# Routing run two groups ahead: routing products moved into spare columns of the conv banks, HOTT double-buffered, and the per-group schedule of VectorE, ScalarE and TensorE rearranged

A Trainium2 kernel in raw Bass, reviewed for correctness before it was run.

## The reference

~~~python
import numpy as np
import jax
import jax.numpy as jnp
def _softmax(x, axis=-1):
    return jax.nn.softmax(x, axis=axis)
def _gelu(x):
    return jax.nn.gelu(x, approximate=True)
def _silu(x):
    return jax.nn.silu(x)
def _sigmoid(x):
    return jax.nn.sigmoid(x)
def _layernorm(x, axis=-1, eps=1e-05):
    m = jnp.mean(x, axis=axis, keepdims=True)
    v = jnp.var(x, axis=axis, keepdims=True)
    return (x - m) / jnp.sqrt(v + eps)
def _scatter_add(tgt, idx, src, axis=0):
    return tgt.at[idx].add(src)
def _segment_sum(src, seg, n):
    return jax.ops.segment_sum(src, seg, n)
kernel_name = 'mk_conv_preact_d1_conv_nchw64_r2_faa51e'
def setup_inputs(seed: int=0):
    np.random.seed(seed)
    _w = jnp.asarray
    def _rec_inputs():
        import jax
        import jax.numpy as jnp
        _gk = jax.random.key(seed)
        x = 7.22e-05 + 1 * jax.random.normal(jax.random.fold_in(_gk, 1), (32, 32, 32, 32), jnp.float32)
        return x
    x = _rec_inputs()
    def _L0_conv_setup():
        import jax, jax.numpy as jnp
        import numpy as np
        PS = 8
        E = 8
        def patchify(x, ps):
            B, C, h, w = x.shape
            nv, nh = (h // ps, w // ps)
            xp = jnp.pad(x, ((0, 0), (0, 0), (1, 1), (1, 1)))
            k = ps + 2
            iv = jnp.arange(nv)[:, None] * ps + jnp.arange(k)[None, :]
            ih = jnp.arange(nh)[:, None] * ps + jnp.arange(k)[None, :]
            win = xp[:, :, iv[:, None, :, None], ih[None, :, None, :]]
            return win.reshape(B * nv * nh, C, k, k)
        def unpatchify(y, h, w, ps):
            y = y[:, :, 1:-1, 1:-1]
            nv, nh = (h // ps, w // ps)
            C = y.shape[1]
            p = y.reshape(-1, C, nv * nh, ps * ps)
            B = p.shape[0]
            p = p.transpose(0, 1, 3, 2)
            p = p.reshape(B, C, ps, ps, nv, nh)
            p = p.transpose(0, 1, 4, 2, 5, 3)
            return p.reshape(B, C, h, w)
        key = jax.random.key(seed)
        k1, k2, k3 = jax.random.split(key, 3)
        C = 32
        x = jax.random.normal(k1, (32, C, 32, 32), dtype=jnp.float32)
        Wg = jax.random.normal(k2, (C, E), dtype=jnp.float32) * 0.05
        bg = jnp.zeros((E,), dtype=jnp.float32)
        Wexp = jax.random.normal(k3, (E, C, C, 3, 3), dtype=jnp.float32) * 0.05
        bexp = jnp.zeros((E, C), dtype=jnp.float32)
        return {'x': x, 'Wg': Wg, 'bg': bg, 'Wexp': Wexp, 'bexp': bexp}
    _L0_conv_all = _L0_conv_setup()
    _L0_conv_in = {k: v for k, v in _L0_conv_all.items() if k in ('Wg', 'bg', 'Wexp', 'bexp')}
    del _L0_conv_all
    return {'x': x, 'L0_conv_Wg': _L0_conv_in['Wg'], 'L0_conv_bg': _L0_conv_in['bg'], 'L0_conv_Wexp': _L0_conv_in['Wexp'], 'L0_conv_bexp': _L0_conv_in['bexp']}
def reference(x, L0_conv_Wg, L0_conv_bg, L0_conv_Wexp, L0_conv_bexp):
    import jax
    import jax.numpy as jnp
    def _L0_conv_ref(x, Wg, bg, Wexp, bexp):
        import jax, jax.numpy as jnp
        import numpy as np
        PS = 8
        E = 8
        def patchify(x, ps):
            B, C, h, w = x.shape
            nv, nh = (h // ps, w // ps)
            xp = jnp.pad(x, ((0, 0), (0, 0), (1, 1), (1, 1)))
            k = ps + 2
            iv = jnp.arange(nv)[:, None] * ps + jnp.arange(k)[None, :]
            ih = jnp.arange(nh)[:, None] * ps + jnp.arange(k)[None, :]
            win = xp[:, :, iv[:, None, :, None], ih[None, :, None, :]]
            return win.reshape(B * nv * nh, C, k, k)
        def unpatchify(y, h, w, ps):
            y = y[:, :, 1:-1, 1:-1]
            nv, nh = (h // ps, w // ps)
            C = y.shape[1]
            p = y.reshape(-1, C, nv * nh, ps * ps)
            B = p.shape[0]
            p = p.transpose(0, 1, 3, 2)
            p = p.reshape(B, C, ps, ps, nv, nh)
            p = p.transpose(0, 1, 4, 2, 5, 3)
            return p.reshape(B, C, h, w)
        B, C, H, W = x.shape
        v_pad = PS - H % PS
        h_pad = PS - W % PS
        x = jnp.pad(x, ((0, 0), (0, 0), (0, v_pad), (0, h_pad)))
        h, w = (x.shape[2], x.shape[3])
        patched = patchify(x, PS)
        feat = patched.mean(axis=(2, 3))
        logits = feat @ Wg + bg
        probs = jax.nn.softmax(logits, axis=-1)
        routing = jax.nn.one_hot(jnp.argmax(logits, axis=-1), E, dtype=probs.dtype) * probs
        def expert(w_, b_):
            y = jax.lax.conv_general_dilated(patched, w_, (1, 1), 'SAME', dimension_numbers=('NCHW', 'OIHW', 'NCHW'))
            return jax.nn.relu(y + b_[None, :, None, None])
        outs = jax.vmap(expert)(Wexp, bexp)
        combined = jnp.einsum('ne,encij->ncij', routing, outs)
        y = unpatchify(combined, h, w, PS)
        return y[:, :, :H, :W]
    def _gn(v, G=32, eps=1e-05):
        B_, C_, H_, W_ = v.shape
        g = v.reshape(B_, G, C_ // G, H_, W_)
        m = jnp.mean(g, axis=(2, 3, 4), keepdims=True)
        s = jnp.var(g, axis=(2, 3, 4), keepdims=True)
        return ((g - m) / jnp.sqrt(s + eps)).reshape(v.shape)
    def _ln_c(v, eps=1e-06):
        m = jnp.mean(v, axis=1, keepdims=True)
        s = jnp.var(v, axis=1, keepdims=True)
        return (v - m) / jnp.sqrt(s + eps)
    def _ln_t(v, eps=1e-05):
        m = jnp.mean(v, axis=-1, keepdims=True)
        s = jnp.var(v, axis=-1, keepdims=True)
        return (v - m) / jnp.sqrt(s + eps)
    def _to_tokens(v):
        B_, C_, H_, W_ = v.shape
        return v.reshape(B_, C_, H_ * W_).transpose(0, 2, 1)
    def _from_tokens(t, like):
        B_, C_, H_, W_ = like.shape
        return t.transpose(0, 2, 1).reshape(B_, C_, H_, W_)
    x = x + _L0_conv_ref(_gn(x), L0_conv_Wg, L0_conv_bg, L0_conv_Wexp, L0_conv_bexp)
    return x
_drawn_inputs = setup_inputs
def setup_inputs(seed=0):
    import zlib
    import numpy as np
    out = dict(_drawn_inputs(seed))
    spreads = {'L0_conv_bg': (0.0, 0.1), 'L0_conv_bexp': (0.0, 0.8)}
    factors = {}
    for name, (base, spread) in spreads.items():
        noise = np.random.default_rng([zlib.crc32(name.encode()), seed]).standard_normal(out[name].shape)
        drawn = base * np.exp(spread * noise) if base else spread * noise
        out[name] = jnp.asarray(drawn.astype(out[name].dtype))
    for name, factor in factors.items():
        out[name] = (out[name] * factor).astype(out[name].dtype)
    return out
~~~

## The kernel before

This version passed the check below.

~~~python
from contextlib import ExitStack
import concourse.bass as bass
from concourse import mybir
B, C, H, W = 32, 32, 32, 32
E, TAPS, PS = 8, 3, 8
NB = 5
NP = NB * NB
KEEP = H // PS
GI, GROUPS = 4, B // 4
GN = GI * NP
PIX = PS * PS
WIN = PS + 2
PITCH = NB * PS + 2
KROWS = PS * WIN
KC = TAPS * C + 1
KP = KC + 1
KW = 128
NW = TAPS * C
WG = C // 16
PARTS = 3
LOT, LOTS = NB, NP // NB
CH = 5
CHUNKS = [(t, min(CH, NW - t)) for t in range(0, NW, CH)]
NCH = len(CHUNKS)
NCB = 4
XB = 4
SQ = 32
HALF = H * W // 2
C_ID, C_BG, C_CODE, C_OWNED, C_OWN, C_SPAN, C_END = 0, 64, 72, 200, 400, 656, 912
ROUTING_AT = ({11: "logits", 14: "select"}, {1: "logits", 5: "select"})
CHUNKS_AT = ((15, 16, 17, 18, 19, 20, 21, 22, 23, 24), (6, 8, 10, 12, 14, 16, 17, 19, 21, 22))
EARLY = 2
PART_LOTS = ((0, EARLY), (EARLY, LOTS))
READS = 2 * GI
LATE_AT = {4: 2, 6: 3, 8: 4}
WARM_UP = (8, 4)
FULL_ROWS = KEEP * PS + 1
def group_order(g):
    has_next, steady = g + 1 < GROUPS, min(g, 1)
    chunks = [("chunk", c) for c in range(NCH)] if has_next else []
    order = []
    for n in range(NP):
        order.append(("conv", n))
        if n in ROUTING_AT[steady] and has_next:
            order.append((ROUTING_AT[steady][n],))
        if n in CHUNKS_AT[steady]:
            order += chunks[:2]
            chunks = chunks[2:]
    return order + chunks
def build(nc, x, gates, weights, consts, ones, out):
    fp32, bf16 = mybir.dt.float32, mybir.dt.bfloat16
    ALU, ACT, AX = mybir.AluOpType, mybir.ActivationFunctionType, mybir.AxisListType
    with ExitStack() as ctx:
        def sb(name, shape, dt=fp32):
            return ctx.enter_context(nc.sbuf_tensor(name, shape, dt))
        def bank(name, banks=1):
            return ctx.enter_context(nc.psum_tensor(name, [128, 512 * banks], fp32))
        def sem(name):
            return ctx.enter_context(nc.semaphore(name))
        XG = [sb(f"XG{u}", [128, GN, KROWS]) for u in range(2)]
        WS = [sb(f"WS{u}", [128, NW, GN]) for u in range(2)]
        XT = [sb(f"XT{i}", [128, H * W]) for i in range(XB)]
        XN = sb("XN", [128, PITCH * PITCH])
        WIND = sb("WIND", [128, NP * WIN * WIN])
        YT = sb("YT", [128, 2, NP * C])
        BLK = sb("BLK", [128, H * W])
        WPF = sb("WPF", [128, NW * KP + KW - KP], bf16)
        CONST = sb("CONST", [128, C_END])
        GATE = sb("GATE", [128, 2 * E * NP])
        STATS = sb("STATS", [128, 12])
        MV = sb("MV", [128, 2])
        VAR, LN, ROOT, RSTD, NEWT = (sb(n, [128, 1]) for n in ("VAR", "LN", "ROOT", "RSTD", "NEWT"))
        SUMS = sb("SUMS", [128, NP])
        ROWS = sb("ROWS", [128, PITCH, NB])
        SHARE = sb("SHARE", [128, 2 * E])
        LOGIT, LMINUS, LEXP, LCODE = (sb(n, [128, E]) for n in ("LOGIT", "LMINUS", "LEXP", "LCODE"))
        LMAX, LSUM, LPICK, PROB = (sb(n, [128, 1]) for n in ("LMAX", "LSUM", "LPICK", "PROB"))
        HOT = sb("HOT", [128, 128], bf16)
        HOTT = sb("HOTT", [128, GN], bf16)
        PTWO = sb("PTWO", [128, 2])
        PBM = [sb(f"PBM{i}", [128, KEEP * W]) for i in range(2)]
        def wide(co, kx):
            at = (co * TAPS + kx) * KP
            return WPF[:, at:at + KW]
        IDB = CONST[:].bitcast(bf16)[:, 2 * C_ID:2 * C_ID + 128]
        BG = CONST[0:GN, C_BG:C_BG + E]
        WROW = WG * TAPS * KP
        spare = XG[1][:].rearrange("p n k -> p (n k)")
        W0 = spare[:, 0:WROW]
        WPART = spare[:, 1024:1024 + PARTS * WROW // 2].bitcast(bf16).rearrange("p (t f) -> p t f", t=PARTS)
        conv_bank = [bank(f"conv_bank{i}") for i in range(NCB)]
        chunk_bank = [bank(f"chunk_bank{i}") for i in range(NCB)]
        windows_dram = [nc.dram_tensor(f"windows{u}", (GI * C * NP, WIN * WIN), fp32).ap() for u in range(2)]
        x_loaded = [sem(f"x_loaded{i}") for i in range(XB)]
        w_loaded, const_loaded, gate_loaded = sem("w_loaded"), sem("const_loaded"), sem("gate_loaded")
        half_loaded = [sem(f"half_loaded{h}") for h in range(2)]
        rest_ready, part_ready, wp_loaded = sem("rest_ready"), sem("part_ready"), sem("wp_loaded")
        wind_zeroed, pads_set, wp_zeroed = sem("wind_zeroed"), sem("pads_set"), sem("wp_zeroed")
        ones_set = [sem(f"ones_set{u}") for u in range(2)]
        chain = sem("chain")
        var_ready, ln_done, root_ready = sem("var_ready"), sem("ln_done"), sem("root_ready")
        normalised = sem("normalised")
        strip_ready, windows_ready, windows_written = sem("strip_ready"), sem("windows_ready"), sem("windows_written")
        share_ready = sem("share_ready")
        early_filled, late_filled = sem("early_filled"), sem("late_filled")
        part_loaded = [[sem(f"part_loaded{u}_{part}") for part in range(2)] for u in range(2)]
        logits_done = sem("logits_done")
        centred, exp_done = sem("centred"), sem("exp_done")
        onehot_ready, select_done, select_copied = sem("onehot_ready"), sem("select_done"), sem("select_copied")
        prob_ready, prob_done, prob_copied = sem("prob_ready"), sem("prob_done"), sem("prob_copied")
        chunk_done, chunk_copied, chunk_copied_dve = sem("chunk_done"), sem("chunk_copied"), sem("chunk_copied_dve")
        conv_done, lot_turned = sem("conv_done"), sem("lot_turned")
        out_ready, out_stored = sem("out_ready"), sem("out_stored")
        x_rows = x.rearrange("(g b) c h w -> g (b c) (h w)", b=GI)
        out_rows = out.rearrange("(g b) c h w -> g (b c) (h w)", b=GI)
        def middle_tap(u, lot):
            first, middle, third = (XG[u][ky * C:(ky + 1) * C].rearrange("p (b n) k -> p b n k", b=GI)
                                    [:, :, lot * LOT:(lot + 1) * LOT] for ky in range(TAPS))
            return [(middle[:, :, :, 0:KROWS - WIN], first[:, :, :, WIN:KROWS]),
                    (middle[:, :, :, KROWS - WIN:KROWS], third[:, :, :, KROWS - 2 * WIN:KROWS - WIN])]
        def copied(g, c):
            if g > 0:
                return chunk_copied, NCH // 2 + (g - 1) * NCH + c + 1
            return (chunk_copied_dve if c % 2 else chunk_copied), c // 2 + 1
        def x_arrived(g):
            return x_loaded[g % XB], 16 * (g // XB + (g % XB > 0))
        def windows_copied(g):
            return (windows_ready, g) if g > 0 else (strip_ready, KEEP)
        def writes_done(g):
            return 16 * (KEEP + g)
        def weights_of(g, c):
            t, n = CHUNKS[c]
            return WS[g % 2][0:KC, t:t + n, :], chunk_bank[c % NCB][0:KC, 0:n * GN].rearrange("p (t n) -> p t n", n=GN)
        def window_copies():
            area, row = WIN * WIN, NP * WIN * WIN
            copies = [(bass.AP(WIND, KEEP * area, [[row, 128], [NB * area, KEEP], [WIN, WIN]]),
                       bass.AP(XN, KEEP * PS, [[PITCH * PITCH, 128], [PS * PITCH, KEEP], [PITCH, WIN]])),
                      (bass.AP(WIND, KEEP * NB * area, [[row, 128], [area, NB], [1, WIN]]),
                       bass.AP(XN, KEEP * PS * PITCH, [[PITCH * PITCH, 128], [PS, NB], [1, WIN]]))]
            copies += [(bass.AP(WIND, v * NB * area, [[row, 128], [area, KEEP], [WIN, WIN], [1, WIN]]),
                        bass.AP(XN, v * PS * PITCH, [[PITCH * PITCH, 128], [PS, KEEP], [PITCH, WIN], [1, WIN]]))
                       for v in range(KEEP)]
            return copies
        block = ctx.enter_context(nc.Block())
        @block.sync
        def _(sp):
            def load_x(g):
                sp.dma_start(XT[g % XB][:], x_rows[g]).then_inc(x_loaded[g % XB], 16)
            def write_windows(g):
                u = g % 2
                sp.wait_ge(*windows_copied(g))
                if g > 1:
                    for part in range(2):
                        sp.wait_ge(part_loaded[u][part], 16 * READS * (g // 2))
                sp.dma_start(windows_dram[u].rearrange("(p k) w -> p (k w)", k=NP), WIND[:]
                             ).then_inc(windows_written, 16)
            def write_strip(v):
                last = NP if v == KEEP - 1 else (v + 1) * NB
                sp.wait_ge(strip_ready, v + 1)
                sp.dma_start(windows_dram[0].rearrange("(p k) w -> p k w", k=NP)[:, v * NB:last, :],
                             WIND[:, v * NB * WIN * WIN:last * WIN * WIN].rearrange("p (k w) -> p k w", w=WIN * WIN)
                             ).then_inc(windows_written, 16)
            def read_patches(g):
                u = g % 2
                sp.wait_ge(windows_written, writes_done(g))
                for part, (lo, hi) in enumerate(PART_LOTS):
                    if g > 1:
                        sp.wait_ge(conv_done, LOTS * (g - 2) + hi)
                    for b in range(GI):
                        some = slice(b * NP + lo * LOT, b * NP + hi * LOT)
                        for ky in (0, 2):
                            sp.dma_start(XG[u][ky * C:(ky + 1) * C, some],
                                         windows_dram[u].rearrange("(n j) w -> j n w", j=C)
                                         [:, some, ky * WIN:ky * WIN + KROWS]
                                         ).then_inc(part_loaded[u][part], 16)
            def stores(g):
                for q in range(2):
                    sp.wait_ge(out_ready, g * 2 + q + 1)
                    sp.dma_start(out_rows[g][:, q * HALF:(q + 1) * HALF],
                                 XT[g % XB][:, q * HALF:(q + 1) * HALF]).then_inc(out_stored, 16)
            def spread(part):
                sp.wait_ge(part_ready, part + 1)
                if part == 0:
                    sp.wait_ge(wp_zeroed, 1)
                sp.dma_start(WPF[part * E:(part + 1) * E, 0:NW * KP],
                             WPART[:, part, :]).then_inc(wp_loaded, 16)
            def set_ones(u):
                sp.dma_start(XG[u][TAPS * C:KC].rearrange("p n k -> p (n k)"), ones).then_inc(ones_set[u], 16)
            for h in range(2):
                sp.dma_start(XT[0][:, h * HALF:(h + 1) * HALF],
                             x_rows[0][:, h * HALF:(h + 1) * HALF]).then_inc(half_loaded[h], 16)
            set_ones(0)
            spread(0)
            load_x(1)
            spread(1)
            write_strip(0)
            spread(2)
            for v in range(1, KEEP):
                write_strip(v)
            read_patches(0)
            load_x(2)
            write_windows(1)
            sp.wait_ge(wp_loaded, 16 * PARTS)
            set_ones(1)
            read_patches(1)
            load_x(3)
            for g in range(GROUPS):
                if g > 0:
                    stores(g - 1)
                if g > 0 and g + XB - 1 < GROUPS:
                    sp.wait_ge(out_stored, 32 * g)
                    load_x(g + XB - 1)
                if g + 2 < GROUPS:
                    write_windows(g + 2)
                    read_patches(g + 2)
            stores(GROUPS - 1)
            sp.wait_ge(out_stored, 32 * GROUPS)
        @block.gpsimd
        def _(pool):
            nc.gpsimd.memset(WPF[:].bitcast(fp32), 0.0).then_inc(wp_zeroed, 1)
            area = WIN * WIN
            edges = (bass.AP(WIND, KEEP * area, [[NP * area, 128], [NB * area, KEEP], [1, area]]),
                     WIND[:, KEEP * NB * area:NP * area])
            for part in range(PARTS - 1):
                pool.wait_ge(part_ready, part + 1)
                nc.gpsimd.tensor_tensor(W0, W0, WPART[:, part, :], ALU.subtract).then_inc(rest_ready, 1)
                if part == 0:
                    for edge in edges:
                        nc.gpsimd.memset(edge, 0.0).then_inc(wind_zeroed, 1)
            pool.wait_ge(rest_ready, PARTS - 1)
            nc.gpsimd.tensor_copy(WPART[:, PARTS - 1, :], W0).then_inc(part_ready, 1)
        @block.vector
        def _(dve):
            steps = [0]
            def then_next(ins):
                steps[0] += 1
                ins.then_inc(chain, 1)
                dve.wait_ge(chain, steps[0])
            def statistics(g):
                if g > 0:
                    dve.wait_ge(*x_arrived(g))
                for h in range(2):
                    if g == 0:
                        dve.wait_ge(half_loaded[h], 16)
                    last = nc.vector.bn_stats(STATS[:, 6 * h:6 * h + 6], XT[g % XB][:, HALF * h:HALF * (h + 1)])
                then_next(last)
                then_next(nc.vector.bn_aggr(MV[:], STATS[:]))
                nc.vector.tensor_scalar(VAR[:], MV[:, 1:2], 1e-5, None, ALU.add).then_inc(var_ready, 1)
            def deviation(g):
                dve.wait_ge(root_ready, g + 1)
                then_next(nc.vector.scalar_tensor_tensor(NEWT[:], ROOT[:], ROOT[:], VAR[:], ALU.mult, ALU.mult))
                then_next(nc.vector.tensor_scalar(NEWT[:], NEWT[:], -0.5, 1.5, ALU.mult, ALU.add))
                then_next(nc.vector.tensor_tensor(RSTD[:], ROOT[:], NEWT[:], ALU.mult))
            def normalise(g):
                if g > 0:
                    dve.wait_ge(*windows_copied(g - 1))
                inside = bass.AP(XN, PITCH + 1, [[PITCH * PITCH, 128], [PITCH, H], [1, W]])
                nc.vector.tensor_scalar(inside, XT[g % XB][:].rearrange("p (h w) -> p h w", w=W),
                                        MV[:, 0:1], RSTD[:],
                                        ALU.subtract, ALU.mult).then_inc(normalised, 1)
                dve.wait_ge(normalised, g + 1)
            def windows(g):
                dve.wait_ge(windows_written, writes_done(g - 1))
                for to, source in window_copies():
                    last = nc.vector.tensor_copy(to, source)
                last.then_inc(windows_ready, 1)
            def sums(g):
                then_next(nc.vector.tensor_reduce(
                    ROWS[:, 0:FULL_ROWS, :],
                    bass.AP(XN, 0, [[PITCH * PITCH, 128], [PITCH, FULL_ROWS], [PS, NB], [1, WIN]]), AX.X, ALU.add))
                then_next(nc.vector.tensor_reduce(
                    SUMS[:].rearrange("p (v h) -> p v h", v=NB),
                    bass.AP(ROWS, 0, [[PITCH * NB, 128], [PS * NB, NB], [1, NB], [NB, WIN]]), AX.X, ALU.add))
                product = BLK[:, 0:2 * E * NP].rearrange("p (e k) -> p e k", k=NP)
                then_next(nc.vector.tensor_tensor(product, bass.AP(SUMS, 0, [[NP, 128], [0, 2 * E], [1, NP]]),
                                                  GATE[:].rearrange("p (e k) -> p e k", k=NP), ALU.mult))
                nc.vector.tensor_reduce(SHARE[:], product, AX.X, ALU.add).then_inc(share_ready, 1)
            def routing(g):
                dve.wait_ge(logits_done, g + 1)
                then_next(nc.vector.scalar_tensor_tensor(LOGIT[0:GN], chunk_bank[0][0:GN, 0:E],
                                                         1.0 / (WIN * WIN), BG, ALU.mult, ALU.add))
                then_next(nc.vector.tensor_reduce(LMAX[0:GN], LOGIT[0:GN], AX.X, ALU.max))
                nc.vector.tensor_scalar(LMINUS[0:GN], LOGIT[0:GN], LMAX[0:GN], None,
                                        ALU.subtract).then_inc(centred, 1)
                dve.wait_ge(centred, g + 1)
                then_next(nc.vector.scalar_tensor_tensor(LCODE[0:GN], LMINUS[0:GN], 0.0,
                                                         CONST[0:GN, C_CODE:C_CODE + E], ALU.is_ge, ALU.mult))
                then_next(nc.vector.tensor_reduce(LPICK[0:GN], LCODE[0:GN], AX.X, ALU.min))
                nc.vector.tensor_scalar(HOT[0:GN], CONST[0:GN, C_CODE:C_CODE + 128], LPICK[0:GN], None, ALU.is_equal).then_inc(onehot_ready, 1)
                dve.wait_ge(exp_done, g + 1)
                nc.vector.reciprocal(PROB[0:GN], LSUM[0:GN]).then_inc(prob_ready, 1)
            def selection(g):
                dve.wait_ge(select_done, g + 1)
                nc.vector.tensor_copy(HOTT[:], chunk_bank[1][:, 0:GN]).then_inc(select_copied, 1)
            def probabilities(g):
                dve.wait_ge(prob_done, g + 1)
                nc.vector.tensor_copy(PTWO[:], chunk_bank[3][:, 0:2]).then_inc(prob_copied, 1)
            def prob_map(g):
                dve.wait_ge(prob_copied, g + 1)
                span = [CONST[:, C_SPAN + KEEP * W * i:C_SPAN + KEEP * W * (i + 1)] for i in range(2)]
                then_next(nc.vector.tensor_scalar(PBM[g % 2][:], span[0], PTWO[:, 0:1], None, ALU.mult))
                then_next(nc.vector.scalar_tensor_tensor(PBM[g % 2][:], span[1], PTWO[:, 1:2], PBM[g % 2][:],
                                                         ALU.mult, ALU.add))
            def early_lots(g):
                u = g % 2
                dve.wait_ge(part_loaded[u][0], 16 * READS * (g // 2 + 1))
                for lot in range(EARLY):
                    for to, source in middle_tap(u, lot):
                        last = nc.vector.tensor_copy(to, source)
                    last.then_inc(early_filled, 1)
            def turn_lot(g, lot):
                at = g * LOTS + lot
                dve.wait_ge(conv_done, at + 1)
                to = bass.AP(YT, lot * LOT * C, [[2 * NP * C, 128], [C, LOT], [NP * C, 2], [1, C]])
                nc.vector.transpose(to, conv_bank[at % NCB][:, 0:LOT * PIX].rearrange("p (n s q) -> p n s q", s=2, q=SQ)
                                    ).then_inc(lot_turned, 1)
            def finish(g):
                dve.wait_ge(lot_turned, (g + 1) * LOTS)
                blocks = bass.AP(YT, 0, [[2 * NP * C, 128], [NB, KEEP], [1, KEEP], [NP * C, 2], [NP, C]])
                then_next(nc.vector.transpose(
                    bass.AP(BLK, 0, [[H * W, 128], [PS * W, KEEP], [PS, KEEP], [W, PS], [1, PS]]), blocks))
                for v in range(KEEP):
                    prob = bass.AP(PBM[g % 2], v * W, [[KEEP * W, 128], [0, PS], [1, W]])
                    strip = BLK[:, v * PS * W:(v + 1) * PS * W].rearrange("p (i h) -> p i h", i=PS)
                    last = nc.vector.scalar_tensor_tensor(strip, strip, 0.0, prob, ALU.max, ALU.mult)
                then_next(last)
                for q in range(2):
                    rows = XT[g % XB][:, q * HALF:(q + 1) * HALF]
                    nc.vector.tensor_tensor(rows, BLK[:, q * HALF:(q + 1) * HALF], rows, ALU.add).then_inc(out_ready, 1)
            def first_chunk(c):
                dve.wait_ge(chunk_done, c + 1)
                to, source = weights_of(0, c)
                nc.vector.tensor_copy(to, source).then_inc(chunk_copied_dve, 1)
            for region in (XN[:], HOT[:], ROWS[:]):
                nc.vector.memset(region, 0.0).then_inc(pads_set, 1)
            statistics(0)
            deviation(0)
            dve.wait_ge(pads_set, 3)
            normalise(0)
            dve.wait_ge(gate_loaded, 16)
            sums(0)
            statistics(1)
            dve.wait_ge(const_loaded, 16)
            routing(0)
            selection(0)
            for c in range(1, NCH, 2):
                first_chunk(c)
            early_lots(0)
            probabilities(0)
            prob_map(0)
            deviation(1)
            normalise(1)
            sums(1)
            windows(1)
            for g in range(GROUPS):
                if g + 1 < GROUPS:
                    routing(g + 1)
                if g + 2 < GROUPS:
                    statistics(g + 2)
                if g + 1 < GROUPS:
                    selection(g + 1)
                    probabilities(g + 1)
                if g > 0:
                    finish(g - 1)
                if g + 1 < GROUPS:
                    prob_map(g + 1)
                turn_lot(g, 0)
                if g + 2 < GROUPS:
                    deviation(g + 2)
                    normalise(g + 2)
                    windows(g + 2)
                turn_lot(g, 1)
                if g + 2 < GROUPS:
                    sums(g + 2)
                turn_lot(g, 2)
                turn_lot(g, 3)
                if g + 1 < GROUPS:
                    early_lots(g + 1)
                turn_lot(g, 4)
            finish(GROUPS - 1)
        @block.scalar
        def _(act):
            def root(g):
                act.wait_ge(var_ready, g + 1)
                nc.scalar.activation(LN[:], VAR[:], ACT.Ln).then_inc(ln_done, 1)
                act.wait_ge(ln_done, g + 1)
                nc.scalar.activation(ROOT[:], LN[:], ACT.Exp, scale=-0.5).then_inc(root_ready, 1)
            def exponent(g):
                act.wait_ge(centred, g + 1)
                nc.scalar.activation(LEXP[0:GN], LMINUS[0:GN], ACT.Exp, accum_out=LSUM[0:GN]).then_inc(exp_done, 1)
            def chunk(g, c):
                act.wait_ge(chunk_done, g * NCH + c + 1)
                to, source = weights_of(g, c)
                nc.scalar.copy(to, source).then_inc(chunk_copied, 1)
            def late_lot(g, lot):
                act.wait_ge(part_loaded[g % 2][1], 16 * READS * (g // 2 + 1))
                for to, source in middle_tap(g % 2, lot):
                    last = nc.scalar.copy(to, source)
                last.then_inc(late_filled, 1)
            act.dma_start(W0, weights).then_inc(w_loaded, 16)
            act.dma_start(CONST[:], consts).then_inc(const_loaded, 16)
            act.dma_start(GATE[:], gates).then_inc(gate_loaded, 16)
            nc.scalar.preload_act_table_set("natural_log_exp_and_others")
            act.wait_ge(w_loaded, 16)
            nc.scalar.copy(WPART[:, 0, :], W0).then_inc(part_ready, 1)
            root(0)
            act.wait_ge(rest_ready, 1)
            nc.scalar.copy(WPART[:, 1, :], W0).then_inc(part_ready, 1)
            act.wait_ge(wind_zeroed, 2)
            act.wait_ge(normalised, 1)
            copies = window_copies()
            for to, source in copies[:2]:
                nc.scalar.copy(to, source)
            for to, source in copies[2:]:
                nc.scalar.copy(to, source).then_inc(strip_ready, 1)
            root(1)
            exponent(0)
            for c in range(0, NCH, 2):
                chunk(0, c)
            for g in range(GROUPS):
                for step in group_order(g):
                    if step[0] == "logits":
                        exponent(g + 1)
                        if g + 2 < GROUPS:
                            root(g + 2)
                    elif step[0] == "conv" and step[1] in LATE_AT:
                        late_lot(g, LATE_AT[step[1]])
                    elif step[0] == "chunk":
                        chunk(g + 1, step[1])
        @block.tensor
        def _(pe):
            def logits(g):
                pe.wait_ge(share_ready, g + 1)
                for i in range(2):
                    last = nc.tensor.matmul(chunk_bank[0][0:GN, 0:E],
                                            CONST[:, C_OWNED + GN * i:C_OWNED + GN * (i + 1)],
                                            SHARE[:, E * i:E * (i + 1)], start=i == 0, stop=i == 1)
                last.then_inc(logits_done, 1)
            def select(g):
                pe.wait_ge(onehot_ready, g + 1)
                nc.tensor.matmul(chunk_bank[1][:, 0:GN], HOT[0:GN, :], IDB[0:GN, 0:GN],
                                 start=True, stop=True).then_inc(select_done, 1)
            def probabilities(g):
                pe.wait_ge(prob_ready, g + 1)
                if g > 0:
                    pe.wait_ge(prob_copied, g)
                for i in range(2):
                    last = nc.tensor.matmul(chunk_bank[3][:, i:i + 1],
                                            CONST[0:GN, C_OWN + 128 * i:C_OWN + 128 * (i + 1)],
                                            PROB[0:GN], start=True, stop=True)
                last.then_inc(prob_done, 1)
            def chunk(g, c):
                t, n = CHUNKS[c]
                if c == 0:
                    pe.wait_ge(select_copied, g + 1)
                if c == 3 and g > 0:
                    pe.wait_ge(prob_copied, g + 1)
                if c >= NCB:
                    pe.wait_ge(*copied(g, c - NCB))
                for j in range(n):
                    kx, co = divmod(t + j, C)
                    last = nc.tensor.matmul(chunk_bank[c % NCB][:, j * GN:(j + 1) * GN],
                                            wide(co, kx), HOTT[:], start=True, stop=True)
                last.then_inc(chunk_done, 1)
            def conv(g, n):
                at = g * LOTS + n // LOT
                for kx in range(TAPS):
                    for b in range(GI):
                        patch = b * NP + n
                        o = conv_bank[at % NCB][b * C:(b + 1) * C, n % LOT * PIX:(n % LOT + 1) * PIX]
                        taps = bass.AP(XG[g % 2], patch * KROWS + kx, [[GN * KROWS, KC], [WIN, PS], [1, PS]])
                        last = nc.tensor.matmul(o, WS[g % 2][0:KC, kx * C:(kx + 1) * C, patch], taps,
                                                start=kx == 0, stop=kx == TAPS - 1)
                return last
            def warm_up(times):
                wide = CONST[:].bitcast(bf16)
                for _ in range(times):
                    nc.tensor.matmul(conv_bank[NCB - 1][:], wide[:, 0:128], wide[:, 0:512], start=True, stop=True)
            pe.wait_ge(const_loaded, 16)
            pe.wait_ge(normalised, 1)
            warm_up(WARM_UP[0])
            logits(0)
            warm_up(WARM_UP[1])
            select(0)
            pe.wait_ge(wp_loaded, 16 * PARTS)
            for c in range(NCH):
                chunk(0, c)
            for g in range(GROUPS):
                for c in (NCH - 2, NCH - 1):
                    pe.wait_ge(*copied(g, c))
                if g == 0:
                    probabilities(0)
                if g < 2:
                    pe.wait_ge(ones_set[g], 16)
                for step in group_order(g):
                    if step[0] == "conv":
                        n = step[1]
                        at = g * LOTS + n // LOT
                        if n % LOT == 0 and n < EARLY * LOT:
                            pe.wait_ge(early_filled, g * EARLY + n // LOT + 1)
                        if n % LOT == 0 and n >= EARLY * LOT:
                            pe.wait_ge(late_filled, g * (LOTS - EARLY) + (n // LOT - EARLY + 1))
                        if n % LOT == 0 and at >= NCB:
                            pe.wait_ge(lot_turned, at - NCB + 1)
                        last = conv(g, n)
                        if n % LOT == LOT - 1:
                            last.then_inc(conv_done, 1)
                    elif step[0] == "logits":
                        logits(g + 1)
                    elif step[0] == "select":
                        select(g + 1)
                        probabilities(g + 1)
                    else:
                        chunk(g + 1, step[1])
def constants(bg):
    import numpy as np
    c = np.zeros((128, C_END), np.float32)
    one = np.float32(1.0).view(np.uint32) >> 16
    c[:, C_ID:C_ID + 64] = (np.eye(128) * one).astype(np.uint16).view(np.float32)
    c[:, C_BG:C_BG + E] = bg
    for b in range(GI):
        for ch in range(C):
            p, first = b * C + ch, NP * ch // C
            for i in range(2):
                if first + i < NP:
                    c[b * NP + first + i, C_OWN + 128 * i + p] = 1.0
                    c[p, C_OWNED + GN * i + b * NP + first + i] = 1.0
                for v in range(KEEP):
                    for h in range(KEEP):
                        own = (NP * ch + NB * v + h) // C == first + i
                        at = C_SPAN + KEEP * W * i + v * W + h * PS
                        c[p, at:at + PS] = float(own)
    c[:, C_CODE:C_CODE + 128] = 1.0
    for part in range(PARTS):
        c[:, C_CODE + part * E:C_CODE + (part + 1) * E] = np.arange(E) - E
    return c
def gate_layout(wg):
    import numpy as np
    m = NP * np.arange(C)[:, None] + np.arange(NP)[None, :]
    second = m // C - m[:, :1] // C
    rows = np.transpose(wg[m % C], (0, 2, 1))
    out = np.stack([np.where((second == i)[:, None, :], rows, np.float32(0)) for i in range(2)], 1)
    return np.ascontiguousarray(np.tile(out.reshape(C, 2 * E * NP), (GI, 1)), np.float32)
def weight_layout(wexp, bexp):
    import numpy as np
    out = np.zeros((E, C, TAPS, KP), np.float32)
    out[:, :, :, 0:TAPS * C] = np.transpose(wexp, (0, 1, 4, 3, 2)).reshape(E, C, TAPS, TAPS * C)
    out[:, :, 0, TAPS * C] = bexp
    return out.reshape(E * C // WG, WG * TAPS * KP)
def kernel(x, L0_conv_Wg, L0_conv_bg, L0_conv_Wexp, L0_conv_bexp):
    import numpy as np
    import concourse.bacc as bacc
    from concourse.bass_utils import run_bass_kernel_spmd
    nc = bacc.Bacc("TRN2", target_bir_lowering=False, num_devices=1)
    given = {"x": x, "gates": gate_layout(np.asarray(L0_conv_Wg)),
             "weights": weight_layout(np.asarray(L0_conv_Wexp), np.asarray(L0_conv_bexp))}
    arrays = {name: np.ascontiguousarray(a) for name, a in given.items()}
    arrays["consts"] = constants(np.asarray(L0_conv_bg))
    arrays["ones"] = np.ones((1, GN * KROWS), np.float32)
    args = [nc.dram_tensor(name, a.shape, mybir.dt.from_np(a.dtype), kind="ExternalInput").ap()
            for name, a in arrays.items()]
    out = nc.dram_tensor("out", (B, C, H, W), mybir.dt.float32, kind="ExternalOutput").ap()
    build(nc, *args, out)
    result = run_bass_kernel_spmd(nc, [arrays], core_ids=[0])
    return result.results[0]["out"]
~~~

## The change

The change takes the routing of a group (logits, one-hot selection, probabilities) out of the chunk banks and puts it in the unused columns 320 to 429 of whichever conv bank is idle. Weight chunks then no longer compete with routing for PSUM. Routing for group g+2 now runs during group g, so the chunks of the next group can start at its first patch, one at a time and evenly spaced. `HOTT` gets two buffers for this, and the order of `root`, `windows`, `early_lots` and `late_lot` is retuned, with a special case for the first group.

~~~diff
--- before.py
+++ after.py
@@ -26,27 +26,32 @@
 XB = 4
 SQ = 32
 HALF = H * W // 2
 C_ID, C_BG, C_CODE, C_OWNED, C_OWN, C_SPAN, C_END = 0, 64, 72, 200, 400, 656, 912
-ROUTING_AT = ({11: "logits", 14: "select"}, {1: "logits", 5: "select"})
-CHUNKS_AT = ((15, 16, 17, 18, 19, 20, 21, 22, 23, 24), (6, 8, 10, 12, 14, 16, 17, 19, 21, 22))
+ROUTING_AT = ({10: ("logits", 1), 13: ("select", 1), 21: ("logits", 2), 24: ("select", 2)},
+              {16: ("logits", 2), 21: ("select", 2)})
+CHUNKS_AT = ((14, 15, 16, 17, 18, 19, 20, 21, 22, 23),
+             (0, 1, 2, 3, 5, 6, 7, 8, 10, 11, 12, 13, 14, 15, 17, 18, 19, 20, 21, 22))
+AT_ONCE = (2, 1)
 EARLY = 2
 PART_LOTS = ((0, EARLY), (EARLY, LOTS))
 READS = 2 * GI
-LATE_AT = {4: 2, 6: 3, 8: 4}
+LATE_AT = {4: 2, 9: 3, 14: 4}
 WARM_UP = (8, 4)
 FULL_ROWS = KEEP * PS + 1
 def group_order(g):
-    has_next, steady = g + 1 < GROUPS, min(g, 1)
-    chunks = [("chunk", c) for c in range(NCH)] if has_next else []
+    steady = min(g, 1)
+    chunks = [("chunk", c) for c in range(NCH)] if g + 1 < GROUPS else []
     order = []
     for n in range(NP):
         order.append(("conv", n))
-        if n in ROUTING_AT[steady] and has_next:
-            order.append((ROUTING_AT[steady][n],))
+        if n in ROUTING_AT[steady]:
+            name, ahead = ROUTING_AT[steady][n]
+            if g + ahead < GROUPS:
+                order.append((name, g + ahead))
         if n in CHUNKS_AT[steady]:
-            order += chunks[:2]
-            chunks = chunks[2:]
+            order += chunks[:AT_ONCE[steady]]
+            chunks = chunks[AT_ONCE[steady]:]
     return order + chunks
 def build(nc, x, gates, weights, consts, ones, out):
     fp32, bf16 = mybir.dt.float32, mybir.dt.bfloat16
     ALU, ACT, AX = mybir.AluOpType, mybir.ActivationFunctionType, mybir.AxisListType
@@ -75,9 +80,9 @@
         SHARE = sb("SHARE", [128, 2 * E])
         LOGIT, LMINUS, LEXP, LCODE = (sb(n, [128, E]) for n in ("LOGIT", "LMINUS", "LEXP", "LCODE"))
         LMAX, LSUM, LPICK, PROB = (sb(n, [128, 1]) for n in ("LMAX", "LSUM", "LPICK", "PROB"))
         HOT = sb("HOT", [128, 128], bf16)
-        HOTT = sb("HOTT", [128, GN], bf16)
+        HOTT = [sb(f"HOTT{i}", [128, GN], bf16) for i in range(2)]
         PTWO = sb("PTWO", [128, 2])
         PBM = [sb(f"PBM{i}", [128, KEEP * W]) for i in range(2)]
         def wide(co, kx):
             at = (co * TAPS + kx) * KP
@@ -89,8 +94,12 @@
         W0 = spare[:, 0:WROW]
         WPART = spare[:, 1024:1024 + PARTS * WROW // 2].bitcast(bf16).rearrange("p (t f) -> p t f", t=PARTS)
         conv_bank = [bank(f"conv_bank{i}") for i in range(NCB)]
         chunk_bank = [bank(f"chunk_bank{i}") for i in range(NCB)]
+        def spare_columns(g):
+            at = conv_bank[max(LOTS * (g - 1), 0) % NCB]
+            return at[0:GN, LOT * PIX:LOT * PIX + E], at[:, LOT * PIX + E:LOT * PIX + E + GN], \
+                at[:, LOT * PIX + E + GN:LOT * PIX + E + GN + 2]
         windows_dram = [nc.dram_tensor(f"windows{u}", (GI * C * NP, WIN * WIN), fp32).ap() for u in range(2)]
         x_loaded = [sem(f"x_loaded{i}") for i in range(XB)]
         w_loaded, const_loaded, gate_loaded = sem("w_loaded"), sem("const_loaded"), sem("gate_loaded")
         half_loaded = [sem(f"half_loaded{h}") for h in range(2)]
@@ -276,9 +285,9 @@
                                                   GATE[:].rearrange("p (e k) -> p e k", k=NP), ALU.mult))
                 nc.vector.tensor_reduce(SHARE[:], product, AX.X, ALU.add).then_inc(share_ready, 1)
             def routing(g):
                 dve.wait_ge(logits_done, g + 1)
-                then_next(nc.vector.scalar_tensor_tensor(LOGIT[0:GN], chunk_bank[0][0:GN, 0:E],
+                then_next(nc.vector.scalar_tensor_tensor(LOGIT[0:GN], spare_columns(g)[0],
                                                          1.0 / (WIN * WIN), BG, ALU.mult, ALU.add))
                 then_next(nc.vector.tensor_reduce(LMAX[0:GN], LOGIT[0:GN], AX.X, ALU.max))
                 nc.vector.tensor_scalar(LMINUS[0:GN], LOGIT[0:GN], LMAX[0:GN], None,
                                         ALU.subtract).then_inc(centred, 1)
@@ -290,12 +299,12 @@
                 dve.wait_ge(exp_done, g + 1)
                 nc.vector.reciprocal(PROB[0:GN], LSUM[0:GN]).then_inc(prob_ready, 1)
             def selection(g):
                 dve.wait_ge(select_done, g + 1)
-                nc.vector.tensor_copy(HOTT[:], chunk_bank[1][:, 0:GN]).then_inc(select_copied, 1)
+                nc.vector.tensor_copy(HOTT[g % 2][:], spare_columns(g)[1]).then_inc(select_copied, 1)
             def probabilities(g):
                 dve.wait_ge(prob_done, g + 1)
-                nc.vector.tensor_copy(PTWO[:], chunk_bank[3][:, 0:2]).then_inc(prob_copied, 1)
+                nc.vector.tensor_copy(PTWO[:], spare_columns(g)[2]).then_inc(prob_copied, 1)
             def prob_map(g):
                 dve.wait_ge(prob_copied, g + 1)
                 span = [CONST[:, C_SPAN + KEEP * W * i:C_SPAN + KEEP * W * (i + 1)] for i in range(2)]
                 then_next(nc.vector.tensor_scalar(PBM[g % 2][:], span[0], PTWO[:, 0:1], None, ALU.mult))
@@ -352,31 +361,40 @@
             normalise(1)
             sums(1)
             windows(1)
             for g in range(GROUPS):
-                if g + 1 < GROUPS:
-                    routing(g + 1)
+                if g == 0:
+                    routing(1)
                 if g + 2 < GROUPS:
                     statistics(g + 2)
-                if g + 1 < GROUPS:
-                    selection(g + 1)
-                    probabilities(g + 1)
+                if g == 0:
+                    selection(1)
+                    probabilities(1)
                 if g > 0:
                     finish(g - 1)
                 if g + 1 < GROUPS:
                     prob_map(g + 1)
                 turn_lot(g, 0)
                 if g + 2 < GROUPS:
                     deviation(g + 2)
                     normalise(g + 2)
-                    windows(g + 2)
+                    if g > 0:
+                        windows(g + 2)
                 turn_lot(g, 1)
                 if g + 2 < GROUPS:
                     sums(g + 2)
                 turn_lot(g, 2)
+                if g + 1 < GROUPS and g > 0:
+                    early_lots(g + 1)
+                if g + 2 < GROUPS:
+                    routing(g + 2)
                 turn_lot(g, 3)
-                if g + 1 < GROUPS:
-                    early_lots(g + 1)
+                if g == 0:
+                    early_lots(1)
+                    windows(2)
+                if g + 2 < GROUPS:
+                    selection(g + 2)
+                    probabilities(g + 2)
                 turn_lot(g, 4)
             finish(GROUPS - 1)
         @block.scalar
         def _(act):
@@ -419,11 +437,11 @@
                 chunk(0, c)
             for g in range(GROUPS):
                 for step in group_order(g):
                     if step[0] == "logits":
-                        exponent(g + 1)
-                        if g + 2 < GROUPS:
-                            root(g + 2)
+                        exponent(step[1])
+                    elif step == ("conv", 1) and g + 2 < GROUPS:
+                        root(g + 2)
                     elif step[0] == "conv" and step[1] in LATE_AT:
                         late_lot(g, LATE_AT[step[1]])
                     elif step[0] == "chunk":
                         chunk(g + 1, step[1])
@@ -431,37 +449,35 @@
         def _(pe):
             def logits(g):
                 pe.wait_ge(share_ready, g + 1)
                 for i in range(2):
-                    last = nc.tensor.matmul(chunk_bank[0][0:GN, 0:E],
+                    last = nc.tensor.matmul(spare_columns(g)[0],
                                             CONST[:, C_OWNED + GN * i:C_OWNED + GN * (i + 1)],
                                             SHARE[:, E * i:E * (i + 1)], start=i == 0, stop=i == 1)
                 last.then_inc(logits_done, 1)
             def select(g):
                 pe.wait_ge(onehot_ready, g + 1)
-                nc.tensor.matmul(chunk_bank[1][:, 0:GN], HOT[0:GN, :], IDB[0:GN, 0:GN],
+                nc.tensor.matmul(spare_columns(g)[1], HOT[0:GN, :], IDB[0:GN, 0:GN],
                                  start=True, stop=True).then_inc(select_done, 1)
             def probabilities(g):
                 pe.wait_ge(prob_ready, g + 1)
                 if g > 0:
                     pe.wait_ge(prob_copied, g)
                 for i in range(2):
-                    last = nc.tensor.matmul(chunk_bank[3][:, i:i + 1],
+                    last = nc.tensor.matmul(spare_columns(g)[2][:, i:i + 1],
                                             CONST[0:GN, C_OWN + 128 * i:C_OWN + 128 * (i + 1)],
                                             PROB[0:GN], start=True, stop=True)
                 last.then_inc(prob_done, 1)
             def chunk(g, c):
                 t, n = CHUNKS[c]
                 if c == 0:
                     pe.wait_ge(select_copied, g + 1)
-                if c == 3 and g > 0:
-                    pe.wait_ge(prob_copied, g + 1)
                 if c >= NCB:
                     pe.wait_ge(*copied(g, c - NCB))
                 for j in range(n):
                     kx, co = divmod(t + j, C)
                     last = nc.tensor.matmul(chunk_bank[c % NCB][:, j * GN:(j + 1) * GN],
-                                            wide(co, kx), HOTT[:], start=True, stop=True)
+                                            wide(co, kx), HOTT[g % 2][:], start=True, stop=True)
                 last.then_inc(chunk_done, 1)
             def conv(g, n):
                 at = g * LOTS + n // LOT
                 for kx in range(TAPS):
@@ -505,12 +521,12 @@
                         last = conv(g, n)
                         if n % LOT == LOT - 1:
                             last.then_inc(conv_done, 1)
                     elif step[0] == "logits":
-                        logits(g + 1)
+                        logits(step[1])
                     elif step[0] == "select":
-                        select(g + 1)
-                        probabilities(g + 1)
+                        select(step[1])
+                        probabilities(step[1])
                     else:
                         chunk(g + 1, step[1])
 def constants(bg):
     import numpy as np
~~~

## The check

The check is the build for the chip, then a run in the instruction-level simulator with its race detector on. The run must end, and the outputs must be finite and agree with the reference within bounds. The ways it can end:

A. it passes
B. a data race: two accesses to the same memory (SBUF, PSUM or DRAM) that nothing orders, a PSUM bank conflict among them
C. a semaphore race: a wait that different increments can meet, or an increment or clear that is not ordered with a wait and can change what the wait sees
D. deadlock or hang: instructions wait on each other for ever, whether the build finds the cycle, the simulator stops, or the run times out
E. NaN or inf turns up in an output or on the way
F. wrong values: finite, but they differ from the reference by more than the check allows
G. a read of memory that was never written or still holds another tile's data, or an access out of bounds
H. the build refuses the kernel: no space, an operand or instruction that the hardware rules do not allow, or a check of the builder such as low-precision accumulation
I. the chip stops the program with an error

## The review, before the run

**Cross-engine order in group 0 (least trusted).** `root` moved on ScalarE from the logits step to `elif step == ("conv", 1) and g + 2 < GROUPS: root(g + 2)`. The order of waits at g = 0 is as follows.

- ScalarE: before the loop it runs `root(0)`, `root(1)`, `exponent(0)` and its chunks. At step ("conv", 1) it runs `root(2)`, which waits `var_ready >= 3`. Its `late_lot(0, 2)` (conv 4) and `exponent(1)` (the logits step after conv 10) come later in the stream.
- VectorE: `statistics(0)` and `statistics(1)` leave `var_ready` at 2. The third increment comes from `statistics(2)`. The loop still begins `if g == 0: routing(1)`, with `statistics(g + 2)` after it. `routing(1)` waits `logits_done >= 2` and later `exp_done >= 2`.
- TensorE: it can run patches 0 to 9. At patch 10 it waits `late_filled >= 1`, which `late_lot(0, 2)` supplies. `logits(1)` comes after conv 10.

So ScalarE waits for `statistics(2)`, which sits behind `routing(1)`. That needs `logits(1)` from TensorE, which is behind a lot that ScalarE has not filled. Even without that lot, `routing(1)` needs `exponent(1)`, which follows `root(2)` on ScalarE. No other instruction increments `var_ready`, `late_filled` or `exp_done`. The cycle is closed on every run. The earlier version placed `root(g + 2)` after `exponent(g + 1)`, matching VectorE's order of routing then statistics.

In groups g >= 1 the new placement is sound. There `statistics(g + 2)` opens the VectorE group and routing comes after `turn_lot(g, 2)`.

**Spare columns and bank sharing (second risk).** The addresses are disjoint: conv uses 0..319, logits 320..327, selection 328..427, probabilities 428..429, all within 512. The PSUM page of the Trainium skill says engines must be kept apart by bank and quadrant, not by address. Three pairs are not ordered at that level:

- `probabilities(0)` on VectorE reads bank 0 while `conv(0, 0)` may already write bank 0. Apart from the waits for the last chunk copies, which come earlier, that conv waits only for `early_filled` and `ones_set`, and `at >= NCB` is false.
- `select(g)` and `probabilities(g)` on TensorE now write one bank. The second waits for `prob_ready` and the older `prob_copied`, not for `select_copied`, so it can run during VectorE's `selection(g)` copy. For g = 0 the chunks lie between and order them.
- For g >= 2 the next conv into that bank waits `lot_turned >= 5(g-2)+2`, which does not cover VectorE's selection and probability copies.

The first pair is reachable before the stall, so a detector that works by bank could report it first. A detector that works by address would see nothing.

**Checked and safe.**
- Logits into a conv bank after its turn: for g >= 2, `share_ready` follows `turn_lot(g-2, 1)` on VectorE. For g = 1, conv lot 4 waits for `turn_lot(0, 0)`, which follows all reads of bank 0's spare columns.
- `HOTT[g % 2]`: `select(g+2)` follows every `chunk(g, c)` in TensorE order, and `selection(g+2)` waits for it.
- `HOT`, `PROB`, `SHARE`, `PTWO` and `PBM`: each routing is followed by its selection and probability copy before the next; `prob_map` precedes the next `PTWO` write.
- Dropping the `c == 3` wait is fine, because chunk bank 3 no longer holds probabilities.
- Chunk counts: 10 × 2 and 20 × 1 both cover NCH = 20.
- `windows(2)` placed late: `normalise(3)` still waits `windows_ready >= 2`, and `early_lots(1)` depends only on `read_patches(1)`.
- PSUM written-bits: each accumulation finishes before another `start` reaches its bank and quadrant.
- Shapes, dtypes and arithmetic are unchanged apart from where the operands sit.

Chances: A 2%, B 27%, C 1%, D 67%, E 0.5%, F 1%, G 0.5%, H 0.5%, I 0.5%.

Forecast: D

## The result

The version failed with a data race.

~~~text
PsumBankConflict: PSUM bank conflict (core 0): PE WRITE(conv_bank0) and the earlier DVE READ(conv_bank0) both use PSUM bank 0, partitions 0-31, and nothing orders them: the earlier instruction is DVE instruction #42 and engine PE is only synchronized with DVE instructions through #39. Two engines may not access one 2048-byte PSUM bank within the same 32-partition quadrant at the same time, reads included and whether or not their bytes overlap (here partitions 0-127 on DVE and 0-31 on PE): the bank is one single-ported RAM per partition and the hardware does not arbitrate. On trn2 the NEFF runs to completion and NRT reports TRAINIUM_NC_ERROR_TYPE_PSUM_COLLISION (NRT_EXEC_COMPLETED_WITH_ERR, code 1004), a colliding read can return corrupted data and a colliding Activation or DVE write is mostly dropped; measured for every pairing of a PE write, an Activation read or write and a DVE read or write in one block, clean across quadrants and across banks. Order the two with a semaphore wait, or put them on different banks. (neuron-cc's scheduler fences such pairs, in a pass concourse does not run; Tile serializes the accesses to each PSUM bank.)
Prior Instruction I-382 : DVE TensorCopy wait:S[prob_done]>=1 out=[dt.float32@PTWO_set:[[2, 128], [1, 2]]] in=[dt.float32@conv_bank0_set+428:[[512, 128], [1, 2]]]  update:S[prob_copied]++1
Current Instruction I-1534 :  PE Matmult wait:S[early_filled]>=1 out=[dt.float32@conv_bank0_set:[[512, 32], [1, 64]]] in=[dt.float32@XG0_set:[[8000, 97], [10, 8], [1, 8]], dt.float32@WS0_set:[[9600, 97], [100, 32]]] start_tensor_calc=True stop_tensor_calc=False tile_size=(128, 32) tile_position=(0, 0) 
~~~

## The repair

A later version passed the same check. Against the failing version:

~~~diff
--- before.py
+++ after.py
@@ -96,9 +96,10 @@
         conv_bank = [bank(f"conv_bank{i}") for i in range(NCB)]
         chunk_bank = [bank(f"chunk_bank{i}") for i in range(NCB)]
         def spare_columns(g):
-            at = conv_bank[max(LOTS * (g - 1), 0) % NCB]
+            at = conv_bank[LOTS * (g - 1) % NCB if g > 1 else 3]
+            shares = conv_bank[2] if g == 0 else at
             return at[0:GN, LOT * PIX:LOT * PIX + E], at[:, LOT * PIX + E:LOT * PIX + E + GN], \
-                at[:, LOT * PIX + E + GN:LOT * PIX + E + GN + 2]
+                shares[:, LOT * PIX + E + GN:LOT * PIX + E + GN + 2]
         windows_dram = [nc.dram_tensor(f"windows{u}", (GI * C * NP, WIN * WIN), fp32).ap() for u in range(2)]
         x_loaded = [sem(f"x_loaded{i}") for i in range(XB)]
         w_loaded, const_loaded, gate_loaded = sem("w_loaded"), sem("const_loaded"), sem("gate_loaded")
@@ -300,6 +301,8 @@
                 nc.vector.reciprocal(PROB[0:GN], LSUM[0:GN]).then_inc(prob_ready, 1)
             def selection(g):
                 dve.wait_ge(select_done, g + 1)
+                if g > 0:
+                    dve.wait_ge(prob_done, g + 1)
                 nc.vector.tensor_copy(HOTT[g % 2][:], spare_columns(g)[1]).then_inc(select_copied, 1)
             def probabilities(g):
                 dve.wait_ge(prob_done, g + 1)
@@ -439,7 +442,9 @@
                 for step in group_order(g):
                     if step[0] == "logits":
                         exponent(step[1])
-                    elif step == ("conv", 1) and g + 2 < GROUPS:
+                        if step[1] == 1:
+                            root(2)
+                    elif step == ("conv", 1) and 0 < g < GROUPS - 2:
                         root(g + 2)
                     elif step[0] == "conv" and step[1] in LATE_AT:
                         late_lot(g, LATE_AT[step[1]])
@@ -449,6 +454,8 @@
         def _(pe):
             def logits(g):
                 pe.wait_ge(share_ready, g + 1)
+                if g > 1:
+                    pe.wait_ge(lot_turned, LOTS * (g - 2) + 2)
                 for i in range(2):
                     last = nc.tensor.matmul(spare_columns(g)[0],
                                             CONST[:, C_OWNED + GN * i:C_OWNED + GN * (i + 1)],
@@ -491,7 +498,7 @@
             def warm_up(times):
                 wide = CONST[:].bitcast(bf16)
                 for _ in range(times):
-                    nc.tensor.matmul(conv_bank[NCB - 1][:], wide[:, 0:128], wide[:, 0:512], start=True, stop=True)
+                    nc.tensor.matmul(conv_bank[0][:], wide[:, 0:128], wide[:, 0:512], start=True, stop=True)
             pe.wait_ge(const_loaded, 16)
             pe.wait_ge(normalised, 1)
             warm_up(WARM_UP[0])
@@ -516,6 +523,10 @@
                             pe.wait_ge(early_filled, g * EARLY + n // LOT + 1)
                         if n % LOT == 0 and n >= EARLY * LOT:
                             pe.wait_ge(late_filled, g * (LOTS - EARLY) + (n // LOT - EARLY + 1))
+                        if g == 0 and n in (2 * LOT, 3 * LOT):
+                            pe.wait_ge(prob_copied, n // LOT - 1)
+                        if g > 0 and n == 0:
+                            pe.wait_ge(prob_copied, min(g + 2, GROUPS))
                         if n % LOT == 0 and at >= NCB:
                             pe.wait_ge(lot_turned, at - NCB + 1)
                         last = conv(g, n)
~~~

## Which parts matter

Each of these was run through the same check:

- the repair without its part at lines 452 to 452 (from `for i in range(2):`) of the failing version: passed the check
- only the part of the repair at lines 99 to 101 (from `at = conv_bank[max(LOTS * (g - 1), 0) % NCB]`) of the failing version: failed with a data race ("PsumBankConflict: PSUM bank conflict (core 0): DVE READ(conv_bank3) and the earlier PE WRITE(conv_bank3) both use PSUM bank 3, partitions 0-31, and nothing orders them: the earlier instruction is PE instruction #14 and engine DVE is only synchronized with PE instructions through #10. Two engines may not access one 2048-byte PSUM bank within the same 32-partition quadrant at the same time, reads included and whether or not their bytes overlap (here partitions 0-127 on PE and 0-99 on DVE): the bank is one single-ported RAM per partition and the hardware do")
- only the part of the repair at lines 494 to 494 (from `nc.tensor.matmul(conv_bank[NCB - 1][:], wide[:, 0:128], wide[:, 0:512]`) of the failing version: failed with a data race ("PsumBankConflict: PSUM bank conflict (core 0): DVE READ(conv_bank0) and the earlier PE WRITE(conv_bank0) both use PSUM bank 0, partitions 0-31, and nothing orders them: the earlier instruction is PE instruction #14 and engine DVE is only synchronized with PE instructions through #10. Two engines may not access one 2048-byte PSUM bank within the same 32-partition quadrant at the same time, reads included and whether or not their bytes overlap (here partitions 0-127 on PE and 0-99 on DVE): the bank is one single-ported RAM per partition and the hardware do")
- the repair without its part at lines 99 to 101 (from `at = conv_bank[max(LOTS * (g - 1), 0) % NCB]`) of the failing version: failed with a data race ("PsumBankConflict: PSUM bank conflict (core 0): DVE READ(conv_bank0) and the earlier PE WRITE(conv_bank0) both use PSUM bank 0, partitions 0-31, and nothing orders them: the earlier instruction is PE instruction #14 and engine DVE is only synchronized with PE instructions through #10. Two engines may not access one 2048-byte PSUM bank within the same 32-partition quadrant at the same time, reads included and whether or not their bytes overlap (here partitions 0-127 on PE and 0-99 on DVE): the bank is one single-ported RAM per partition and the hardware do")
- the repair without its part at lines 303 to 303 (from `nc.vector.tensor_copy(HOTT[g % 2][:], spare_columns(g)[1]).then_inc(se`) of the failing version: failed with a data race ("PsumBankConflict: PSUM bank conflict (core 0): DVE READ(conv_bank3) and the earlier PE WRITE(conv_bank3) both use PSUM bank 3, partitions 0-31, and nothing orders them: the earlier instruction is PE instruction #286 and engine DVE is only synchronized with PE instructions through #284. Two engines may not access one 2048-byte PSUM bank within the same 32-partition quadrant at the same time, reads included and whether or not their bytes overlap (here partitions 0-127 on PE and 0-127 on DVE): the bank is one single-ported RAM per partition and the hardware")
- the repair without its part at lines 442 to 442 (from `elif step == ("conv", 1) and g + 2 < GROUPS:`) of the failing version: deadlocked ("DeadlockException: Deadlock detected! / simulate(): machine quiescent with 28 timeline(s) still parked — deadlock: /   core 0 I-1010: parked on SemWait { wait: SyncWait { sync_type: semaphore, id: 118, ant_name: Some("var_ready"), wait_mode: sem_ge_imm, wait_value: Some(3), wait_reg: None }, receive_overhead_ns: 8 }")

## Why

**The fault.** `spare_columns(g)` puts routing products into a conv bank: `at = conv_bank[max(LOTS * (g - 1), 0) % NCB]`. For g = 0 this is bank 0, and `conv(0, 0)` writes the same bank because `at % NCB` is 0.

TensorE issues `probabilities(0)` just before the first conv. VectorE waits for `prob_done` and copies columns 428 and 429 to `PTWO`. Nothing makes the conv wait for that copy. It waits for `ones_set`, for `early_filled` >= 1 and for chunk copies that come earlier, and `at >= NCB` is false.

The tool's numbers agree. `early_lots(0)` issues two copies per lot, and the first `early_filled` increment sits on the second copy of lot 0. If that is VectorE #39, lot 1's copies are #40 and #41, and the copy in `probabilities(0)` is #42. The conv knows VectorE only through #39. Columns 0 to 63 and 428 to 429 do not overlap, but the bank and partitions 0-31 are shared. Earlier, these products lay in `chunk_bank[3]`, which no conv writes.

**The repair of this pair.** The shares of group 0 move to `conv_bank[2]`, and `pe.wait_ge(prob_copied, n // LOT - 1)` holds the conv at n = 10, the first to write bank 2, until `prob_copied` is 1. That is real ordering. At n = 15 the same line waits for 2, which protects bank 3, where group 1's routing now lies. No run removes these conv waits alone (not run).

The warm-up move belongs to the bank move. With only lines 99 to 101, warm-up and logits share bank 3. Counting 8 warm-ups, 2 logits matmuls and 4 warm-ups gives #10 and #14, the numbers in that message. Without lines 99 to 101, or with only line 494, they share bank 0 and the same conflict appears there. These three runs stop at that conflict, so they do not test the reported pair.

**A second race.** Without `dve.wait_ge(prob_done, g + 1)` in `selection`, the check fails on bank 3, PE #286 against #284. The count is 14 + 1 select + 96 chunk matmuls + 2 + 14 patches × 12 + 2 logits = 283. So #284 is `select(1)`, and #285 and #286 are `probabilities(1)`. They write the bank with nothing ordering them against VectorE's copy of the selection. The failing version has the same structure in bank 0.

**A third race, by reading.** For g > 0, the first conv of group g uses the spare bank of group g+1. Its `lot_turned` wait reaches only `turn_lot(g-1, 1)`, while the selection and probability copies come after `turn_lot(g-1, 3)`. The repair adds `prob_copied` >= `min(g + 2, GROUPS)`. No run isolates this line (not run).

**A deadlock behind the race.** In group 0, ScalarE has `root(2)` at ("conv", 1), before `late_lot(0, 2)` and `exponent(1)`. VectorE has `routing(1)` before `statistics(2)`. So `root(2)` waits for the third `var_ready`, which stands behind `routing(1)`. That waits for `exponent(1)`, which stands behind `root(2)`. Without the part at line 442 the run deadlocks, parked on `var_ready` >= 3. In the failing version the race is reported first, because conv patches 0 to 9 run before TensorE stops at patch 10.

**No part in it.** The `lot_turned` wait in `logits` (line 452) can go: the check passes without it. `share_ready` already follows `turn_lot(g-2, 1)` in VectorE order.

**Not settled.** Keeping bank 0 and waiting for `prob_copied` >= 1 before `conv(0, 0)` should order the reported pair, but it was not run, and the second and third races and the deadlock would remain.

## On a chip

Yes: the PSUM page of the Trainium skill says a TensorE write that meets a VectorE read in one bank and quadrant raises `PSUM_COLLISION` (status 1004) and that colliding reads mostly return wrong data, which here would spoil `PTWO` and the scaling of group 0. Harm needs the two accesses to overlap in time, which no run on a chip shows. By the code, this version would also hang in group 0 whatever the race does.

## The review in hindsight

The review named the cause and chose another letter. It wrote that "`probabilities(0)` on VectorE reads bank 0 while `conv(0, 0)` may already write bank 0" and that the conv "waits only for `early_filled` and `ones_set`". This is the reported pair. It also named the race between `probabilities` and `selection` that a partial run later showed, and the `root(2)` deadlock, which another partial run confirmed. Its claim that `share_ready` covers the logits bank was borne out by the run without line 452.

The step that went wrong is the ranking: "a detector that works by bank could report it first. A detector that works by address would see nothing." It left open which kind the detector was, though the check counts a PSUM bank conflict as a data race, and the review itself had cited the rule by bank and quadrant.

It had also settled the order of events: "The first pair is reachable before the stall." By the tool's messages, the race is reported at a current instruction, while the deadlock is reported once the machine is quiescent. TensorE runs patches 0 to 9 before it parks at patch 10, and `conv(0, 0)` is the first of them. Its own findings therefore pointed to B ahead of D.

## What to carry to other kernels

When scratch products move into the unused columns of a PSUM bank, disjoint columns do not prevent a bank conflict: for each read of the bank by another engine, find the waits that order it against the TensorE writes into that bank before and after it, warm-up matmuls included. Check the first trip separately, where guards such as `at >= NCB` are off. When a version holds both a race and a deadlock, place both on the timeline: a conflict that runs before the engines park is what the check reports first.
